# A change to a kernel

A Trainium2 kernel in Tile for eight cores. Each change is traced through the code before it is run; then its result is given, and at the end why.

## The inputs

From the reference program:

~~~python
kernel_name = 'mk_conv_preact_d1_conv_nhwc256_868303'
_drawn_inputs = setup_float32
def setup_float32(seed: int = 0):
    np.random.seed(seed)
    _w = jnp.asarray
    def _rec_inputs():
        import jax
        import jax.numpy as jnp
        _gk = jax.random.key(0)
        x = 7.22e-05 + 1 * jax.random.normal(jax.random.fold_in(_gk, 1), (32, 32, 32, 256), jnp.float32)
        return x
    x = _rec_inputs()
    def _L0_conv_setup():
        import jax, jax.numpy as jnp
        import numpy as np
        C = 256
        key = jax.random.key(0)
        ks = jax.random.split(key, 9)
        B, H, W = (32, 32, 32)
        s = C ** (-0.5)
        inputs = jax.random.normal(ks[0], (B, H, W, C), jnp.float32)
        Wq = jax.random.normal(ks[1], (C, C), jnp.float32) * s
        Wk = jax.random.normal(ks[2], (C, C), jnp.float32) * s
        Wv = jax.random.normal(ks[3], (C, C), jnp.float32) * s
        Wo = jax.random.normal(ks[4], (C, C), jnp.float32) * s
        bq = jnp.zeros((C,), jnp.float32)
        bk = jnp.zeros((C,), jnp.float32)
        bv = jnp.zeros((C,), jnp.float32)
        bo = jnp.zeros((C,), jnp.float32)
        return {'inputs': inputs, 'Wq': Wq, 'bq': bq, 'Wk': Wk, 'bk': bk, 'Wv': Wv, 'bv': bv, 'Wo': Wo, 'bo': bo}
    _L0_conv_all = _L0_conv_setup()
    _L0_conv_in = {k: v for k, v in _L0_conv_all.items() if k in ('Wq', 'bq', 'Wk', 'bk', 'Wv', 'bv', 'Wo', 'bo', )}
    del _L0_conv_all
    return {
        "x": x,
        "L0_conv_Wq": _L0_conv_in["Wq"],
        "L0_conv_bq": _L0_conv_in["bq"],
        "L0_conv_Wk": _L0_conv_in["Wk"],
        "L0_conv_bk": _L0_conv_in["bk"],
        "L0_conv_Wv": _L0_conv_in["Wv"],
        "L0_conv_bv": _L0_conv_in["bv"],
        "L0_conv_Wo": _L0_conv_in["Wo"],
        "L0_conv_bo": _L0_conv_in["bo"],
    }
def setup_float32(seed=0):
    import zlib
    import numpy as np
    out = dict(_drawn_inputs(seed))
    spreads = {'L0_conv_bq': (0.0, 0.8),
     'L0_conv_bk': (0.0, 0.8),
     'L0_conv_bv': (0.0, 0.1),
     'L0_conv_bo': (0.0, 0.1)}
    factors = {}
    for name, (base, spread) in spreads.items():
        noise = np.random.default_rng([zlib.crc32(name.encode()), seed]).standard_normal(out[name].shape)
        drawn = base * np.exp(spread * noise) if base else spread * noise
        out[name] = jnp.asarray(drawn.astype(out[name].dtype))
    for name, factor in factors.items():
        out[name] = (out[name] * factor).astype(out[name].dtype)
    return out
def setup_inputs():
    return {k: jnp.asarray(v).astype(jnp.bfloat16) for k, v in setup_float32(0).items()}
~~~

## The kernel

This version passes the check below.

~~~python
from contextlib import ExitStack
import concourse.bass as bass
import concourse.tile as tile
from concourse import mybir
from concourse.kernels.custom_comms import collective
from concourse.libnrt import (
    PhysicalAddress,
    get_dma_mask_from_physical,
    logical_to_physical_core_id,
)
F32 = mybir.dt.float32
BF16 = mybir.dt.bfloat16
ALU = mybir.AluOpType
ACT = mybir.ActivationFunctionType
ET = mybir.EngineType
N_CORES = 8
B = 4
C = 256
T = 1024
VW = 264
QT = 256
NU = B * T // QT
DEN_LO, DEN_HI = 1e-25, 1e25
PIECES = [(b, j, 4) for b in range(B - 1) for j in (0, 4)][:-1] + [
    (B - 2, 4, 2), (B - 2, 6, 2), (B - 1, 0, 2), (B - 1, 2, 2)] + [(B - 1, j, 1) for j in range(4, 8)]
SOLO = len(PIECES) - 7
def input_shard_spec():
    return {"x": (("core_a", "core_b", "hbm"), None, None, None)}
def _phys(arm, rank):
    base = arm.logical - arm.logical % 8
    return logical_to_physical_core_id(base + rank, arm.node_id_4 & 1, trn_type="TRN2")
def kernel(tc, ins, outs):
    nc = tc.nc
    x, out = ins["x"], outs[0]
    x_rows = x[:, :, :, :].rearrange("b h w c -> b (h w) c")
    x_d = x_rows.rearrange("b (j p) c -> b p j c", p=128)
    out_d = out[:, :, :, :].rearrange("b h w c -> b (h w) c").rearrange(
        "(r b) (j p) c -> b p r j c", b=B, p=128)
    with ExitStack() as es:
        const = es.enter_context(tc.sbuf_pool(name="const", bufs=1))
        big = es.enter_context(tc.sbuf_pool(name="big", bufs=1))
        work = es.enter_context(tc.sbuf_pool(name="work", bufs=2))
        ppool = es.enter_context(tc.sbuf_pool(name="ppool", bufs=3))
        small = es.enter_context(tc.sbuf_pool(name="small", bufs=4))
        ps_s = es.enter_context(tc.psum_pool(name="ps_s", bufs=2))
        ps_o = es.enter_context(tc.psum_pool(name="ps_o", bufs=2))
        ps_p = es.enter_context(tc.psum_pool(name="ps_p", bufs=2))
        xn = [big.tile([128, 8, C], BF16, name=f"xn{b}") for b in range(B)]
        xT = [big.tile([128, 2, T], BF16, name=f"xT{b}") for b in range(B)]
        wq = const.tile([128, 2, C], BF16, name="wq")
        wk = const.tile([128, 2, C], BF16, name="wk")
        wv = const.tile([128, 2, C], BF16, name="wv")
        wo = const.tile([128, 2, C], BF16, name="wo")
        bqc = const.tile([128, 2], BF16, name="bqc")
        bvc = const.tile([128, 2], BF16, name="bvc")
        bor = const.tile([1, C], BF16, name="bor")
        for i in range(4):
            nc.sync.dma_start(out=xn[0][:, 2 * i:2 * i + 2, :], in_=x_d[0][:, 2 * i:2 * i + 2, :])
        for t, nm in ((wq, "L0_conv_Wq"), (wk, "L0_conv_Wk"), (wv, "L0_conv_Wv"), (wo, "L0_conv_Wo")):
            nc.sync.dma_start(out=t[:], in_=ins[nm][:, :].rearrange("(k p) c -> p k c", p=128))
        with nc.allow_non_contiguous_dma(reason="256 bias values, one per partition"):
            nc.scalar.dma_start(out=bqc[:], in_=ins["L0_conv_bq"][:].rearrange("(e p) -> p e", p=128))
            nc.scalar.dma_start(out=bvc[:], in_=ins["L0_conv_bv"][:].rearrange("(e p) -> p e", p=128))
        nc.scalar.dma_start(out=bor[:], in_=ins["L0_conv_bo"][None, :])
        for b in range(1, B):
            nc.sync.dma_start_transpose(out=xT[b][:], in_=x_rows[b])
        for b in range(1, B):
            nc.sync.dma_start(out=xn[b][:], in_=x_d[b])
        es.enter_context(tc.manual_schedule(engines={ET.PE, ET.DVE, ET.Activation, ET.Pool}))
        warm = const.tile([128, 128], BF16, name="warm")
        nc.vector.memset(warm[:], 0.0)
        ident = const.tile([128, 128], BF16, name="ident")
        nc.gpsimd.memset(ident[:], 1.0)
        nc.gpsimd.affine_select(out=ident[:], in_=ident[:], pattern=[[-1, 128]], base=0,
                                channel_multiplier=1, compare_op=ALU.is_equal, fill=0.0)
        gmat = const.tile([128, 16, 8], F32, name="gmat")
        nc.gpsimd.memset(gmat[:], 1.0 / 8.0)
        nc.gpsimd.affine_select(out=gmat[:], in_=gmat[:], pattern=[[-8, 16], [0, 8]], base=0,
                                channel_multiplier=1, compare_op=ALU.is_ge, fill=0.0)
        nc.gpsimd.affine_select(out=gmat[:], in_=gmat[:], pattern=[[8, 16], [0, 8]], base=7,
                                channel_multiplier=-1, compare_op=ALU.is_ge, fill=0.0)
        gmat0 = const.tile([128, 16, 8], F32, name="gmat0")
        nc.gpsimd.tensor_scalar(gmat0[:], gmat[:], 1.0 / T, None, ALU.mult)
        ones = const.tile([128, 128], BF16, name="ones")
        nc.vector.memset(ones[:], 1.0)
        mhalf = const.tile([128, 2], F32, name="mhalf")
        nc.vector.memset(mhalf[:], -0.5)
        vt = [big.tile([128, 8, VW], BF16, name=f"vt{i}") for i in range(2)]
        for v in vt:
            nc.vector.memset(v[:, :, C:C + 1], 1.0)
        mm = const.tile([128, 2, C], BF16, name="mm")
        wp = const.tile([128, 2, C], BF16, name="wp")
        ucol = const.tile([128, 2], F32, name="ucol")
        bb = const.tile([128, C], F32, name="bb")
        bvs = const.tile([128, 2, 128], BF16, name="bvs")
        wT = {}
        def evac(eng, out, in_):
            (nc.scalar.copy if eng is nc.scalar else eng.tensor_copy)(out=out, in_=in_)
        def w_transpose(nm, w, eng):
            t = const.tile([128, 2, C], BF16, name=f"w{nm}T")
            pt = ps_o.tile([128, 2, C], BF16, name="pt", tag="o")
            for e in range(2):
                for k in range(2):
                    nc.tensor.transpose(pt[:, e, k * 128:(k + 1) * 128],
                                        w[:, k, e * 128:(e + 1) * 128], ident[:])
            evac(eng, t[:], pt[:])
            wT[nm] = t
        def w_product(dst, lt, rt, engs):
            for c in range(2):
                pm = ps_o.tile([128, C], F32, name="pm", tag="o")
                for e in range(2):
                    nc.tensor.matmul(pm[:], lhsT=lt[:, e, c * 128:(c + 1) * 128],
                                     rhs=rt[:, e, :], start=(e == 0), stop=(e == 1))
                evac(engs[c], dst[:, c, :], pm[:])
        def u_col():
            pu = ps_o.tile([128, 2], F32, name="pu", tag="o")
            for c in range(2):
                for e in range(2):
                    nc.tensor.matmul(pu[:, c:c + 1], lhsT=wT["k"][:, e, c * 128:(c + 1) * 128],
                                     rhs=bqc[:, e:e + 1], start=(e == 0), stop=(e == 1))
            nc.vector.tensor_copy(out=ucol[:], in_=pu[:])
        def b_row():
            pbb = ps_o.tile([128, C], F32, name="pbb", tag="o")
            for e in range(2):
                nc.tensor.matmul(pbb[:], lhsT=bvs[:, e, :], rhs=wo[:, e, :], start=(e == 0), stop=False)
            nc.tensor.matmul(pbb[:], lhsT=ones[0:1, :], rhs=bor[:], start=False, stop=True)
            nc.vector.tensor_copy(out=bb[:], in_=pbb[:])
        def group(pg, mv, mat):
            nc.tensor.matmul(pg.rearrange("p a b -> p (a b)"), lhsT=mat[:].rearrange("p a b -> p (a b)"),
                             rhs=mv[:].rearrange("p a b -> p (a b)"), start=True, stop=True)
            msq = small.tile([128, 2], F32, name="msq")
            g = small.tile([128, 2], F32, name="g")
            nc.vector.tensor_copy(out=g[:], in_=pg[:, :, 0])
            var = small.tile([128, 2], F32, name="var")
            nc.vector.tensor_scalar(var[:], pg[:, :, 1], 1e-5, None, ALU.add)
            nc.vector.tensor_tensor(msq[:], g[:], g[:], ALU.mult)
            for k in range(2):
                nc.vector.tensor_scalar(var[:, k:k + 1], var[:, k:k + 1], msq[:, k:k + 1], 1e-5,
                                        ALU.subtract, ALU.max)
            rstd = small.tile([128, 2], F32, name="rstd")
            nc.gpsimd.tensor_tensor(rstd[:], var[:], mhalf[:], ALU.pow)
            return g, rstd
        def normalise(b, g, rstd, cols, k, src=None):
            nc.vector.tensor_scalar(xT[b][:, k, cols], (src or xT[b][:, k, :])[:, cols], g[:, k:k + 1], rstd[:, k:k + 1],
                                    ALU.subtract, ALU.mult)
        halves = [slice(0, 512), slice(512, 1024)]
        stats = {}
        def norm_stats(b, k):
            if k == 0:
                stats[b] = small.tile([128, 2, 2, 6], F32, name="st"), small.tile([128, 2, 2], F32, name="mv")
            st, mv = stats[b]
            for h in range(2):
                nc.vector.bn_stats(out=st[:, k, h, :], in_=xT[b][:, k, halves[h]])
            nc.vector.bn_aggr(out=mv[:, k, :], in_=st[:, k, :, :].rearrange("p a b -> p (a b)"))
            if k:
                sq = small.tile([128, 2], F32, name="sq")
                nc.vector.tensor_tensor(sq[:], mv[:, :, 0], mv[:, :, 0], ALU.mult)
                nc.vector.tensor_tensor(mv[:, :, 1], mv[:, :, 1], sq[:], ALU.add)
        def norm_apply(b):
            pg = ps_p.tile([128, 2, 2], F32, name="pg", tag="p")
            g, rstd = group(pg[:], stats[b][1], gmat)
            for k in range(2):
                normalise(b, g, rstd, slice(0, T), k)
        tT = {}
        def proj_t(b, i, p=None):
            h, c = divmod(i, 2)
            if i == 0:
                tT[b] = work.tile([128, 2, T], BF16, name="tT")
            t = tT[b]
            cols = halves[h]
            if p is None:
                p = ps_p.tile([128, 512], F32, name="pt2", tag="p")[:]
            for k in range(2):
                nc.tensor.matmul(p, lhsT=mm[:, k, c * 128:(c + 1) * 128],
                                 rhs=xT[b][:, k, cols], start=(k == 0), stop=(k == 1))
            if c and b == 0:
                nc.vector.tensor_scalar(t[:, c, cols], p, ucol[:, c:c + 1], None, ALU.add)
            else:
                nc.scalar.activation(out=t[:, c, cols], in_=p, func=ACT.Identity, bias=ucol[:, c:c + 1])
        def proj_v(b, jj):
            v = vt[b % 2]
            p = ps_p.tile([128, 2, C], F32, name="pv", tag="p")
            for i in range(2):
                j = 2 * jj + i
                for k in range(2):
                    nc.tensor.matmul(p[:, i, :], lhsT=xT[b][:, k, j * 128:(j + 1) * 128],
                                     rhs=wp[:, k, :], start=(k == 0), stop=(k == 1))
            nc.vector.tensor_tensor(v[:, 2 * jj:2 * jj + 2, 0:C], p[:],
                                    bb[:].unsqueeze(1).broadcast_to([128, 2, C]), ALU.add)
        pT = {}
        def scores(u, mp):
            b, q = divmod(u, B)
            if mp == 0:
                pT[u] = ppool.tile([128, 8, QT], BF16, name="pT")
            p = ps_s.tile([128, 4, QT], F32, name="ps", tag="ps")
            for i in range(4):
                m = 4 * mp + i
                for k in range(2):
                    nc.tensor.matmul(p[:, i, :], lhsT=xT[b][:, k, m * 128:(m + 1) * 128],
                                     rhs=tT[b][:, k, q * QT:(q + 1) * QT],
                                     start=(k == 0), stop=(k == 1))
            nc.scalar.activation(out=pT[u][:, 4 * mp:4 * mp + 4, :], in_=p[:], func=ACT.Exp, scale=1.0 / 16.0)
        recv = [big.tile([128, 7, nj, C], BF16, name=f"recv{i}") for i, (_, _, nj) in enumerate(PIECES)]
        y = [big.tile([128, nj, C], BF16, name=f"y{i}") for i, (_, _, nj) in enumerate(PIECES)]
        y_at = {8 * b + j + d: (i, d) for i, (b, j, nj) in enumerate(PIECES) for d in range(nj)}
        rinv = const.tile([128, 2 * NU], F32, name="rinv")
        def attend(u, i):
            b, q = divmod(u, B)
            p = ps_o.tile([128, C + 1], F32, name="po", tag="o")
            for m in range(8):
                nc.tensor.matmul(p[:], lhsT=pT[u][:, m, i * 128:(i + 1) * 128],
                                 rhs=vt[b % 2][:, m, 0:C + 1], start=(m == 0), stop=(m == 7))
            n = 2 * u + i
            piece, d = y_at[n]
            r = rinv[:, n:n + 1]
            nc.vector.reciprocal(out=r, in_=p[:, C:C + 1])
            nc.vector.scalar_tensor_tensor(y[piece][:, d, :], p[:, 0:C], r, xn[b][:, 2 * q + i, :],
                                           ALU.mult, ALU.add)
            if d == PIECES[piece][2] - 1:
                ship(piece)
        flag = const.tile([128, 1], BF16, name="flag")
        flags = const.tile([128, N_CORES, 1], BF16, name="flags")
        unsafe = const.tile([1, 1], mybir.dt.int32, name="unsafe")
        def check_send():
            kept = const.tile([128, 2 * NU], F32, name="kept")
            same = const.tile([128, 2 * NU], F32, name="same")
            nc.vector.tensor_scalar(kept[:], rinv[:], 1.0 / DEN_HI, 1.0 / DEN_LO, ALU.max, ALU.min)
            with nc.allow_low_precision("counts up to 32"):
                nc.vector.scalar_tensor_tensor(same[:], kept[:], 1.0, rinv[:], ALU.mult, ALU.is_equal,
                                               accum_out=flag[:])
            cc = state["cc"]
            cc.remote_dma_broadcast_einops(flags[:], flag[:], remote_sem=cc.sems[-1], repeat="R p f -> S p R f")
        def check_recv():
            cc = state["cc"]
            cc.wait_inc(cc.sems[-1], 16, acquire=[flags[:]])
            pf = ps_o.tile([1, N_CORES], F32, name="pf", tag="o")
            nc.tensor.matmul(pf[:], lhsT=ones[:, 0:1], rhs=flags[:, :, 0], start=True, stop=True)
            count = small.tile([1, 1], F32, name="count")
            nc.vector.reduce_sum(out=count[:], in_=pf[:], axis=mybir.AxisListType.X)
            nc.vector.tensor_scalar(unsafe[:], count[:], float(N_CORES * 128 * 2 * NU), None, ALU.not_equal)
            return nc.values_load(unsafe[0:1, 0:1])
        y_all = nc.dram_tensor("y_all", [B * T, C], BF16)
        g_all = nc.dram_tensor("g_all", [N_CORES * B * T, C], BF16)
        def exact():
            for b in range(B):
                for i in range(4):
                    proj_t(b, i)
                for i in range(4):
                    proj_v(b, i)
                with tc.For_i(0, 8) as n:
                    p = ps_s.tile([128, 2, 512], F32, name="ps", tag="ps")
                    for h in range(2):
                        for k in range(2):
                            nc.tensor.matmul(p[:, h, :], lhsT=tT[b][:, k, bass.ds(n * 128, 128)],
                                             rhs=xT[b][:, k, h * 512:(h + 1) * 512],
                                             start=(k == 0), stop=(k == 1))
                    top = small.tile([128, 1], F32, name="top")
                    nc.vector.reduce_max(out=top[:], in_=p[:], axis=mybir.AxisListType.XY)
                    nc.vector.tensor_scalar(top[:], top[:], -1.0 / 16.0, None, ALU.mult)
                    pp = ppool.tile([128, 8, QT], BF16, name="pT")
                    nc.scalar.activation(out=pp[:, 0:4, :], in_=p[:].rearrange("p (a b) c -> p a (b c)", a=2)
                                         .rearrange("p a (b c) -> p (a b) c", c=QT),
                                         func=ACT.Exp, bias=top[:], scale=1.0 / 16.0)
                    row = pp[:].rearrange("p a b -> p (a b)")
                    pt = ps_p.tile([128, T], BF16, name="px", tag="p")
                    for m in range(8):
                        nc.tensor.transpose(pt[:, m * 128:(m + 1) * 128], row[:, m * 128:(m + 1) * 128], ident[:])
                    nc.vector.tensor_copy(out=row[:, T:2 * T], in_=pt[:])
                    po = ps_o.tile([128, C + 1], F32, name="po", tag="o")
                    for m in range(8):
                        nc.tensor.matmul(po[:], lhsT=row[:, T + m * 128:T + (m + 1) * 128],
                                         rhs=vt[b % 2][:, m, 0:C + 1], start=(m == 0), stop=(m == 7))
                    r = small.tile([128, 1], F32, name="r")
                    nc.vector.reciprocal(out=r[:], in_=po[:, C:C + 1])
                    yy = small.tile([128, C], BF16, name="yy")
                    nc.vector.scalar_tensor_tensor(yy[:], po[:, 0:C], r[:], xn[b][:, bass.ds(n, 1), :].rearrange("p a c -> p (a c)"), ALU.mult, ALU.add)
                    nc.gpsimd.dma_start(out=y_all[bass.ds(n * 128 + 8 * b * 128, 128), :], in_=yy[:])
            collective(tc, "AllGather", ALU.bypass, groups, [y_all[:, :]], [g_all[:, :]])
            nc.gpsimd.dma_start(out=out[:, :, :, :].rearrange("b h w c -> (b h w) c"), in_=g_all[:, :])
        groups = [list(range(N_CORES))]
        near, far = range(1, 4), range(4, 8)
        state = {"stack": ExitStack()}
        def ship(i):
            if i == 0:
                state["cc"] = state["stack"].enter_context(tc.collective(
                    replica_groups=groups, shared_outs=[r[:] for r in recv] + [flags[:]],
                    sems=2 * len(PIECES) - SOLO + 2))
            cc = state["cc"]
            b, j, nj = PIECES[i]
            sem = {r: cc.sems[i if i < SOLO else 2 * i - SOLO + (r in far)] for r in range(1, 8)}
            for arm in tc.SwitchCoreId([ET.Pool, ET.SP], n=256):
                rank = arm.logical % 8
                if rank:
                    dst = _phys(arm, 0)
                    pa = PhysicalAddress.from_phys(dst, node_id=arm.node_id_4)
                    cc.remote_dma(recv[i][:, rank - 1, :, :].rearrange("p a b -> p (a b)"),
                                  y[i][:].rearrange("p a b -> p (a b)"),
                                  remote_sem=sem[rank], local_sem=cc.sems[-2], pid=pa.pnc, routing_id=pa.rid,
                                  dma_engine_mask=get_dma_mask_from_physical(arm.pa.phys, dst))
                else:
                    if i == 0:
                        cc.wait_entry_barrier(synchronizes=[recv[i][:]])
                    nc.sync.dma_start(out=out_d[b][:, 0, j:j + nj, :], in_=y[i][:])
                    for ranks in (range(1, 8),) if i < SOLO else (near, far):
                        total = sum(bin(get_dma_mask_from_physical(_phys(arm, r), arm.pa.phys)).count("1")
                                    for r in ranks)
                        part = recv[i][:, ranks[0] - 1:ranks[-1], :, :]
                        cc.wait_inc(sem[ranks[0]], total, acquire=[part])
                        if nj > 2:
                            for r in ranks:
                                nc.sync.dma_start(out=out_d[b][:, r, j:j + nj, :], in_=recv[i][:, r - 1, :, :])
                        else:
                            for d in range(nj):
                                nc.sync.dma_start(out=out_d[b][:, ranks[0]:ranks[-1] + 1, j + d, :],
                                                  in_=part[:, :, d, :])
        def sent():
            cc = state["cc"]
            for arm in tc.SwitchCoreId([ET.Pool], n=256):
                if arm.logical % 8:
                    mask = get_dma_mask_from_physical(arm.pa.phys, _phys(arm, 0))
                    cc.wait_inc(cc.sems[-2], bin(mask).count("1") * len(PIECES),
                                acquire_for_writing=[t[:] for t in y], block_collective=True)
        pw = ps_o.tile([128, 128], F32, name="pw", tag="o")
        for i in range(20):
            nc.tensor.matmul(pw[:], lhsT=warm[:], rhs=warm[:], start=True, stop=True)
        px = [ps_p.tile([128, T], BF16, name="px", tag="p") for _ in range(2)]
        gram = ps_s.tile([128, 2, 512], F32, name="gram", tag="ps")
        sums = ps_s.tile([128, 2, 512], F32, name="sums", tag="ps")
        for j in range(8):
            for k in range(2):
                blk = xn[0][:, j, k * 128:(k + 1) * 128]
                nc.tensor.matmul(gram[:, k, 0:128], lhsT=blk, rhs=blk, start=(j == 0), stop=(j == 7))
                nc.tensor.matmul(sums[:, k, 0:1], lhsT=blk, rhs=ones[:, 0:1], start=(j == 0), stop=(j == 7))
                nc.tensor.transpose(px[k][:, j * 128:(j + 1) * 128], blk, ident[:])
        mv = small.tile([128, 2, 2], F32, name="mv0")
        for k in range(2):
            junk = small.tile([128, 128], F32, name="junk")
            nc.vector.scalar_tensor_tensor(junk[:], gram[:, k, 0:128], 1.0, ident[:], ALU.mult, ALU.mult,
                                           accum_out=mv[:, k, 1:2])
        nc.vector.tensor_copy(out=mv[:, :, 0], in_=sums[:, :, 0])
        w_transpose("q", wq, nc.scalar)
        w_transpose("k", wk, nc.scalar)
        g, rstd = group(sums[:, 0, 8:12].rearrange("p (a b) -> p a b", a=2), mv, gmat0)
        w_product(mm, wT["q"], wT["k"], (nc.scalar, nc.scalar))
        nc.gpsimd.tensor_copy(out=bvs[:], in_=bvc[:].unsqueeze(2).broadcast_to([128, 2, 128]))
        u_col()
        for h in range(2):
            for k in range(2):
                normalise(0, g, rstd, halves[h], k, px[k][:])
        w_transpose("v", wv, nc.scalar)
        first = ps_s.tile([128, 2, 512], F32, name="first", tag="ps")
        for i in range(2):
            proj_t(0, i, first[:, i, :])
        w_product(wp, wT["v"], wo, (nc.scalar, nc.scalar))
        proj_t(0, 2)
        proj_t(0, 3)
        b_row()
        for i in range(2):
            scores(0, i)
            proj_v(0, 2 * i)
            proj_v(0, 2 * i + 1)
        for u in range(NU):
            b, q = divmod(u, B)
            nxt = b + 1 < B
            for i in range(2):
                if u + 1 < NU:
                    scores(u + 1, i)
                if nxt and q == 1 and i == 1:
                    norm_apply(b + 1)
                if nxt and q >= 2:
                    for e in (2 * i, 2 * i + 1):
                        (proj_t if q == 2 else proj_v)(b + 1, e)
                attend(u, i)
                if nxt and q == 0:
                    norm_stats(b + 1, i)
        check_send()
        sent()
        bad = check_recv()
        state["stack"].close()
        with tc.If(bad != 0, preferred_fallthrough_block=False):
            exact()
~~~

## The check

Each version is built for the chip and then run in the instruction-level simulator with its race detector on. The run must end, and the outputs must be finite and agree with the reference within bounds. A version can fail by a data race, a semaphore race, a deadlock, NaN or inf, wrong values, a read of memory that it has not written, or a refusal by the build. The simulator fills memory that was never written with NaN and refuses most reads of bytes that still belong to an earlier tile. Tile gives a tile its slot at its first write; tiles of one tag take their slots in the order in which the code first writes them, while other ready work may be reordered; a deadlock over slots is found when the kernel is built. The race detector takes semaphore waits and drains, with what follows from them, as order. Queue order serves between TensorE's matmuls and transposes, except in the row-tile case below; on another engine it does not order a compute instruction's write after an earlier compute instruction's read, whatever the distance. It also counts as data races, when nothing orders them, two engines on one PSUM bank and 32-partition quadrant, reads included; two matmuls from different row tiles of one tiling mode into one bank and quadrant; and two Pool instructions in which different Q7 cores both read or both write the same 16 partitions, the cores being counted from each operand's start partition. A wait on an engine's compute instruction covers its earlier compute instructions. Most reads of SBUF or PSUM bytes last written under another tensor's name are refused, padding included.

## Change 1, to the kernel above

~~~diff
--- before.py
+++ after.py
@@ -59,9 +59,9 @@
         for t, nm in ((wq, "L0_conv_Wq"), (wk, "L0_conv_Wk"), (wv, "L0_conv_Wv"), (wo, "L0_conv_Wo")):
             nc.sync.dma_start(out=t[:], in_=ins[nm][:, :].rearrange("(k p) c -> p k c", p=128))
         with nc.allow_non_contiguous_dma(reason="256 bias values, one per partition"):
-            nc.scalar.dma_start(out=bqc[:], in_=ins["L0_conv_bq"][:].rearrange("(e p) -> p e", p=128))
-            nc.scalar.dma_start(out=bvc[:], in_=ins["L0_conv_bv"][:].rearrange("(e p) -> p e", p=128))
-        nc.scalar.dma_start(out=bor[:], in_=ins["L0_conv_bo"][None, :])
+            nc.sync.dma_start(out=bqc[:], in_=ins["L0_conv_bq"][:].rearrange("(e p) -> p e", p=128))
+            nc.sync.dma_start(out=bvc[:], in_=ins["L0_conv_bv"][:].rearrange("(e p) -> p e", p=128))
+        nc.sync.dma_start(out=bor[:], in_=ins["L0_conv_bo"][None, :])
         for b in range(1, B):
             nc.sync.dma_start_transpose(out=xT[b][:], in_=x_rows[b])
         for b in range(1, B):
@@ -118,7 +118,7 @@
                 for e in range(2):
                     nc.tensor.matmul(pu[:, c:c + 1], lhsT=wT["k"][:, e, c * 128:(c + 1) * 128],
                                      rhs=bqc[:, e:e + 1], start=(e == 0), stop=(e == 1))
-            nc.vector.tensor_copy(out=ucol[:], in_=pu[:])
+            evac(nc.scalar, ucol[:], pu[:])
         def b_row():
             pbb = ps_o.tile([128, C], F32, name="pbb", tag="o")
             for e in range(2):
@@ -126,8 +126,9 @@
             nc.tensor.matmul(pbb[:], lhsT=ones[0:1, :], rhs=bor[:], start=False, stop=True)
             nc.vector.tensor_copy(out=bb[:], in_=pbb[:])
         def group(pg, mv, mat):
-            nc.tensor.matmul(pg.rearrange("p a b -> p (a b)"), lhsT=mat[:].rearrange("p a b -> p (a b)"),
-                             rhs=mv[:].rearrange("p a b -> p (a b)"), start=True, stop=True)
+            for i, part in enumerate(mv):
+                nc.tensor.matmul(pg.rearrange("p a b -> p (a b)"), lhsT=mat[:].rearrange("p a b -> p (a b)"),
+                                 rhs=part[:].rearrange("p a b -> p (a b)"), start=(i == 0), stop=(i == len(mv) - 1))
             msq = small.tile([128, 2], F32, name="msq")
             g = small.tile([128, 2], F32, name="g")
             nc.vector.tensor_copy(out=g[:], in_=pg[:, :, 0])
@@ -140,8 +141,8 @@
             rstd = small.tile([128, 2], F32, name="rstd")
             nc.gpsimd.tensor_tensor(rstd[:], var[:], mhalf[:], ALU.pow)
             return g, rstd
-        def normalise(b, g, rstd, cols, k, src=None):
-            nc.vector.tensor_scalar(xT[b][:, k, cols], (src or xT[b][:, k, :])[:, cols], g[:, k:k + 1], rstd[:, k:k + 1],
+        def normalise(b, g, rstd, cols, k):
+            nc.vector.tensor_scalar(xT[b][:, k, cols], xT[b][:, k, cols], g[:, k:k + 1], rstd[:, k:k + 1],
                                     ALU.subtract, ALU.mult)
         halves = [slice(0, 512), slice(512, 1024)]
         stats = {}
@@ -158,7 +159,7 @@
                 nc.vector.tensor_tensor(mv[:, :, 1], mv[:, :, 1], sq[:], ALU.add)
         def norm_apply(b):
             pg = ps_p.tile([128, 2, 2], F32, name="pg", tag="p")
-            g, rstd = group(pg[:], stats[b][1], gmat)
+            g, rstd = group(pg[:], stats[b][1:], gmat)
             for k in range(2):
                 normalise(b, g, rstd, slice(0, T), k)
         tT = {}
@@ -272,7 +273,7 @@
                                          rhs=vt[b % 2][:, m, 0:C + 1], start=(m == 0), stop=(m == 7))
                     r = small.tile([128, 1], F32, name="r")
                     nc.vector.reciprocal(out=r[:], in_=po[:, C:C + 1])
-                    yy = small.tile([128, C], BF16, name="yy")
+                    yy = small.tile([128, C], BF16, name="yy", bufs=1)
                     nc.vector.scalar_tensor_tensor(yy[:], po[:, 0:C], r[:], xn[b][:, bass.ds(n, 1), :].rearrange("p a c -> p (a c)"), ALU.mult, ALU.add)
                     nc.gpsimd.dma_start(out=y_all[bass.ds(n * 128 + 8 * b * 128, 128), :], in_=yy[:])
             collective(tc, "AllGather", ALU.bypass, groups, [y_all[:, :]], [g_all[:, :]])
@@ -321,37 +322,45 @@
                     cc.wait_inc(cc.sems[-2], bin(mask).count("1") * len(PIECES),
                                 acquire_for_writing=[t[:] for t in y], block_collective=True)
         pw = ps_o.tile([128, 128], F32, name="pw", tag="o")
-        for i in range(20):
+        for i in range(18):
             nc.tensor.matmul(pw[:], lhsT=warm[:], rhs=warm[:], start=True, stop=True)
-        px = [ps_p.tile([128, T], BF16, name="px", tag="p") for _ in range(2)]
-        gram = ps_s.tile([128, 2, 512], F32, name="gram", tag="ps")
-        sums = ps_s.tile([128, 2, 512], F32, name="sums", tag="ps")
+        px = [ps_s.tile([128, 2, T], BF16, name="px", tag="ps") for _ in range(2)]
+        sums = [ps_p.tile([128, 8], F32, name="sums", tag="p") for _ in range(2)]
+        mv = [small.tile([128, 2, 2], F32, name="mv0") for _ in range(2)]
+        nc.vector.memset(mv[1][:], 0.0)
         for j in range(8):
+            h = j // 4
             for k in range(2):
                 blk = xn[0][:, j, k * 128:(k + 1) * 128]
-                nc.tensor.matmul(gram[:, k, 0:128], lhsT=blk, rhs=blk, start=(j == 0), stop=(j == 7))
-                nc.tensor.matmul(sums[:, k, 0:1], lhsT=blk, rhs=ones[:, 0:1], start=(j == 0), stop=(j == 7))
-                nc.tensor.transpose(px[k][:, j * 128:(j + 1) * 128], blk, ident[:])
-        mv = small.tile([128, 2, 2], F32, name="mv0")
+                nc.tensor.matmul(sums[k][:, 0:1], lhsT=blk, rhs=ones[:, 0:1], start=(j == 0), stop=(j == 7))
+                nc.tensor.transpose(px[h][:, k, (j % 4) * 128:(j % 4 + 1) * 128], blk, ident[:])
+            if j % 4 == 3:
+                junk = [small.tile([128, 512], BF16, name=f"junk{k}", bufs=1) for k in range(2)]
+                nc.scalar.activation(out=junk[0][:], in_=px[h][:, 0, 0:512], func=ACT.Square,
+                                     accum_out=mv[h][:, 0, 1:2])
+                raw = xT[0][:, 1, halves[h]]
+                nc.vector.tensor_copy(out=raw, in_=px[h][:, 1, 0:512])
+                nc.vector.scalar_tensor_tensor(junk[1][:], raw, 1.0, raw, ALU.mult, ALU.mult,
+                                               accum_out=mv[h][:, 1, 1:2])
         for k in range(2):
-            junk = small.tile([128, 128], F32, name="junk")
-            nc.vector.scalar_tensor_tensor(junk[:], gram[:, k, 0:128], 1.0, ident[:], ALU.mult, ALU.mult,
-                                           accum_out=mv[:, k, 1:2])
-        nc.vector.tensor_copy(out=mv[:, :, 0], in_=sums[:, :, 0])
+            nc.vector.tensor_copy(out=mv[0][:, k, 0:1], in_=sums[k][:, 0:1])
         w_transpose("q", wq, nc.scalar)
-        w_transpose("k", wk, nc.scalar)
-        g, rstd = group(sums[:, 0, 8:12].rearrange("p (a b) -> p a b", a=2), mv, gmat0)
+        w_transpose("k", wk, nc.vector)
+        g, rstd = group(sums[0][:, 4:8].rearrange("p (a b) -> p a b", a=2), mv, gmat0)
         w_product(mm, wT["q"], wT["k"], (nc.scalar, nc.scalar))
+        w_transpose("v", wv, nc.vector)
+        u_col()
+        nmr = small.tile([128, 1], F32, name="nmr")
+        nc.vector.scalar_tensor_tensor(nmr[:], g[:, 0:1], -1.0, rstd[:, 0:1], ALU.mult, ALU.mult)
+        for h in range(2):
+            normalise(0, g, rstd, halves[h], 1)
+            nc.scalar.activation(out=xT[0][:, 0, halves[h]], in_=px[h][:, 0, 0:512], func=ACT.Identity,
+                                 bias=nmr[:], scale=rstd[:, 0:1])
         nc.gpsimd.tensor_copy(out=bvs[:], in_=bvc[:].unsqueeze(2).broadcast_to([128, 2, 128]))
-        u_col()
-        for h in range(2):
-            for k in range(2):
-                normalise(0, g, rstd, halves[h], k, px[k][:])
-        w_transpose("v", wv, nc.scalar)
         first = ps_s.tile([128, 2, 512], F32, name="first", tag="ps")
         for i in range(2):
             proj_t(0, i, first[:, i, :])
-        w_product(wp, wT["v"], wo, (nc.scalar, nc.scalar))
+        w_product(wp, wT["v"], wo, (nc.scalar, nc.vector))
         proj_t(0, 2)
         proj_t(0, 3)
         b_row()
~~~

### Trace

1. Hunks in order.
   - The three bias loads move from `nc.scalar` to `nc.sync`.
   - `u_col` evacuates `pu` on ScalarE.
   - `group` takes a sequence of moving operands and chains them.
   - `normalise` loses `src` and works in place on `xT`.
   - `norm_apply` passes `stats[b][1:]`.
   - `yy` gets `bufs=1`.
   - The opening block is rewritten: 18 warm matmuls; `px` in `ps_s`, tag "ps"; `sums` as two tiles in `ps_p`, tag "p"; no `gram`; two `mv0` tiles; sums of squares by an ACT Square and a DVE multiply; `nmr`; ACT applies k=0.
   - Several evacuations change engine, and `w_transpose("v")` and `u_col` move earlier.

2. Bias loads. `bqc`, `bvc` and `bor` keep shape and destination, and the two strided ones stay inside `allow_non_contiguous_dma`. First readers are `u_col`, the `bvs` copy and `b_row`. Tile derives their waits from the tiles whichever queue issues. The DMA transposes remain a single SP stream, so the Trainium skill's warning (DMA page) about two transposing streams in flight does not arise.

3. PSUM sizes. `px` is `[128, 2, T]` BF16: 2·1024·2 = 4096 B, two banks, equal to `[128, 2, 512]` F32. `ps_s` holds 2·2 = 4 banks, `ps_p` 2, `ps_o` 2: eight, as before. `px[h][:, k, ...]` starts at byte 2048·k, so k picks the bank. Columns reach 512, which is 1024 B of that bank.

4. Accumulation bits. Could a transpose clear the running column sum? `sums[0]` and `sums[1]` are separate `ps_p` tiles, one bank each, while transposes write only `ps_s` banks. At j=0 `start=True`, j=1..6 neither, j=7 stop: one open group per bank. Transposes of 1- or 2-byte elements, as these BF16 ones, never accumulate. The chains stay intact.

5. Bank conflicts at j=3. ACT reads `px[0][:, 0, 0:512]` (bank 0 of the tile) and DVE copies `px[0][:, 1, 0:512]` (bank 1). PE continues at j=4 in `px[1]`, another tile. Both reads wait for transposes j=0..3. At j=7 the same happens with `px[1]`. No two engines share a bank unsynchronised.

6. Who writes `mv`? `mv[1]` is memset to 0. `mv[h][:, 0, 1:2]` comes from the ACT accumulator and `mv[h][:, 1, 1:2]` from DVE. `mv[0][:, 0, 0:1]` and `mv[0][:, 1, 0:1]` come from `sums[k]` after j=7. All four columns of both tiles are written before `group` reads them. The memset and the later accumulator writes overlap on columns only by tracked write-after-write.

7. Does the second Square continue from the first one's accumulator, doubling the first half? The printed lines issue each as a separate instruction with its own `accum_out`; the builder's reset of the accumulator is not printed. The Trainium skill's ScalarE tables page says the results along the free dim are added into the engine's accumulator, without stating the reset. This rests on builder behaviour and stays a small residual risk. `accum_out` is F32, while the earlier `allow_low_precision` wraps a BF16 `accum_out`; here, of the two instructions' outputs, only the discarded `junk` is BF16.

8. Statistics. For k=0: `mv[0]` = (sum over 1024, squares of tokens 0..511), `mv[1]` = (0, squares of 512..1023). `group` runs i=0 with start, i=1 with stop, adding both under `gmat0` = 1/8/1024. Columns 4..7 become (mean k0, second moment k0, mean k1, second moment k1), so `pg[:, :, 0]` reads columns 4 and 6. The start clears bits in the bank of `sums[0]`, but its column 0 was finished and copied, and the matmul depends on that copy through `mv[0]`. For b≥1, `stats[b][1:]` is a one-element tuple: start and stop both true.

9. Normalisation. k=1: `raw` holds the transposed BF16 values, and `normalise` subtracts g and multiplies by rstd with identical input and output patterns, so no shifted overlap exists. k=0: `nmr` = (g·−1)·rstd, and Identity(x·rstd + nmr) = (x − g)·rstd. Scale and bias are `[128,1]` F32 pointers, which the Trainium skill's ScalarE page allows. Only columns 0:512 of each bank are read, all written. The DVE product of `raw` with itself has both inputs in one quadrant.

10. Slots and engine orders.
    - "ps": px0, px1, `first`, then `scores`. `first` needs the last px0 reader, the ACT apply at h=0. That waits on `nmr`, then DVE, Pool `rstd` and `group`, all earlier on PE than `first`.
    - "p": sums0, sums1, then `proj_t(0, 2)`. sums0 is freed by the `g` and `var` reads, sums1 by its copy.
    - "o": pw, pt q, pt k, pm, pm, pt v, pu, pm, pm, pbb. pm c0 needs q's ACT evacuation; pm c1 needs k's DVE evacuation, which precedes the `group` reads on DVE. pt v and pu need the two mm evacuations on ACT. The wp pm pair needs v's evacuation on DVE and `ucol`'s on ACT; both precede what waits for PE later.
    - ACT runs Square, Square, q, mm, mm, `ucol`, apply, apply, `proj_t`. No entry waits on a PE instruction behind `first`. No cycle.

11. Repeated tags. `junk0` and `junk1` have one slot, written twice by the same engine and never read; the second write follows the first's release, which depends on nothing later. `yy` has one slot; DVE's write waits for the previous Pool DMA, and that DMA depends only on its own `yy`. No circular wait.

12. SBUF space, padding tiles to 32 B.
    - const 13,664.
    - big 16,384 + 16,384 + 8,448 + 114,688 + 16,384 = 172,288.
    - work 8,192; ppool 12,288.
    - small formerly 5,760; now 448·4 + 512 + 1,024 + 1,024 = 4,352.
    - Total 210,784 B against about 208 KiB, less than the former 212,192.

13. Remaining engine changes. ScalarE and VectorE may both read PSUM. The ACT evacuation writes F32 `ucol`, later a pointer for ACT and DVE with tracked dependencies. Pool still touches only SBUF (`rstd`, `bvs`). `wT["v"]` and `bvs` precede their readers `w_product(wp, ...)` and `b_row`.

14. Weighing. No step gives a certain failure. The riskiest new access is `first` taking px0's slot while ACT still reads px0 for the apply; the slot release after `nc.scalar.activation(out=xT[0][:, 0, halves[h]], ...)` closes it. The accumulator reset of step 7 is the main doubt. The forecast is a pass.

Verdict before the run: it passes the check (chance of passing: 87 in 100).

### Result

The version passed the check.

## Why change 1 passed

A near version was refused by the build:

~~~text
AssertionError: scalar_tensor_tensor: in0 and in1 cannot both be in PSUM; an instruction reads at most one non-scalar input from PSUM (copy one to SBUF first)
~~~

From that version to this one (the hunks that bear on the fault; 2 others are left out):

~~~diff
--- before.py
+++ after.py
@@ -336,9 +336,11 @@
                 nc.tensor.transpose(px[h][:, k, (j % 4) * 128:(j % 4 + 1) * 128], blk, ident[:])
             if j % 4 == 3:
-                junk = [small.tile([128, 512], BF16, name=f"junk{k}", bufs=2) for k in range(2)]
+                junk = [small.tile([128, 512], BF16, name=f"junk{k}", bufs=1) for k in range(2)]
                 nc.scalar.activation(out=junk[0][:], in_=px[h][:, 0, 0:512], func=ACT.Square,
                                      accum_out=mv[h][:, 0, 1:2])
-                nc.vector.scalar_tensor_tensor(junk[1][:], px[h][:, 1, 0:512], 1.0, px[h][:, 1, 0:512],
-                                               ALU.mult, ALU.mult, accum_out=mv[h][:, 1, 1:2])
+                raw = xT[0][:, 1, halves[h]]
+                nc.vector.tensor_copy(out=raw, in_=px[h][:, 1, 0:512])
+                nc.vector.scalar_tensor_tensor(junk[1][:], raw, 1.0, raw, ALU.mult, ALU.mult,
+                                               accum_out=mv[h][:, 1, 1:2])
         for k in range(2):
             nc.vector.tensor_copy(out=mv[0][:, k, 0:1], in_=sums[k][:, 0:1])
@@ -347,12 +349,12 @@
         g, rstd = group(sums[0][:, 4:8].rearrange("p (a b) -> p a b", a=2), mv, gmat0)
         w_product(mm, wT["q"], wT["k"], (nc.scalar, nc.scalar))
+        w_transpose("v", wv, nc.vector)
         u_col()
         nmr = small.tile([128, 1], F32, name="nmr")
-        nc.vector.scalar_tensor_tensor(nmr[:], g[:, 1:2], -1.0, rstd[:, 1:2], ALU.mult, ALU.mult)
+        nc.vector.scalar_tensor_tensor(nmr[:], g[:, 0:1], -1.0, rstd[:, 0:1], ALU.mult, ALU.mult)
         for h in range(2):
-            normalise(0, g, rstd, halves[h], 0, px[h][:, 0, 0:512])
-            nc.scalar.activation(out=xT[0][:, 1, halves[h]], in_=px[h][:, 1, 0:512], func=ACT.Identity,
-                                 bias=nmr[:], scale=rstd[:, 1:2])
-        w_transpose("v", wv, nc.gpsimd)
+            normalise(0, g, rstd, halves[h], 1)
+            nc.scalar.activation(out=xT[0][:, 0, halves[h]], in_=px[h][:, 0, 0:512], func=ACT.Identity,
+                                 bias=nmr[:], scale=rstd[:, 0:1])
         nc.gpsimd.tensor_copy(out=bvs[:], in_=bvc[:].unsqueeze(2).broadcast_to([128, 2, 128]))
         first = ps_s.tile([128, 2, 512], F32, name="first", tag="ps")
~~~

The place most easily broken is the sum of squares for k=1, where one VectorE instruction needs the same transposed values twice while they lie in PSUM. The passing version first runs `nc.vector.tensor_copy(out=raw, in_=px[h][:, 1, 0:512])` with `raw = xT[0][:, 1, halves[h]]`, an SBUF tile. The multiply then takes `raw` for both tensor inputs, so neither comes from PSUM.

The near version passed `px[h][:, 1, 0:512]` as in0 and in1 of `scalar_tensor_tensor`, and its message says exactly that: "in0 and in1 cannot both be in PSUM". The rule stands in the message and in the Trainium skill's PSUM page, which allows a VectorE instruction at most one tensor input from PSUM and says a second one reads as zeros.

The copy also supplies what the in-place `normalise(0, g, rstd, halves[h], 1)` later reads. k=0 avoids the rule by an ACT `Square` with a single input.

The near version also had `w_transpose("v", wv, nc.gpsimd)`, whose evacuation would read PSUM on Pool; here it is `nc.vector`. The message does not reach that line. On the statistics, `mv[1]` is zeroed and both tiles are chained through `group`, so the first and second moments add up over all 1024 tokens.

The trace in hindsight. The forecast was right. Steps 6, 8 and 9 carry the values; step 9 names `raw` for both multiply inputs, and step 13 checks engine access, but neither states the limit of one PSUM tensor input, which is the point the near version broke.

Step 10 is false in "all earlier on PE than `first`": of the list given, only `group`'s matmul runs on PE; `nmr` is on DVE and `rstd` on Pool. The order still closes, because that matmul precedes `first`. Step 12's small total recounts: 4,352 B, and 210,784 B overall, below the limit of about 208 KiB.

Step 7 rested on the unprinted accumulator reset; the pass settles that doubt for the simulator only, and the chip is not run.

To carry over. When a VectorE sum of squares is moved onto transposed data in PSUM, check that at most one tensor input of the instruction comes from PSUM, and that an SBUF copy of those bytes is written before the multiply.
